# A change to a kernel

A Trainium2 kernel in raw Bass. Each change is traced through the code before it is run; then its result is given, and at the end why.

## The inputs

From the reference program:

~~~python
kernel_name = 'mk_adaln_ffn_d2_seqx_r8_70a462'
~~~

The reference program's inputs, by name, type and shape:

~~~text
x: float32 [128, 32, 256]
itok_B_1_198: int32 [128]
itok_Bx257_0_4111: int32 [128, 257]
itok_B_37_3939: int32 [128]
L0_cond_weights: float32 [200, 32, 32]
L0_ffn_gate_weight: float32 [8, 256]
L0_ffn_gate_lora_A: float32 [16, 256]
L0_ffn_gate_lora_B: float32 [8, 16]
L0_ffn_gate_up_proj: float32 [8, 256, 256]
L0_ffn_down_proj: float32 [8, 128, 256]
L0_ffn_gup_lora_A: float32 [8, 16, 256]
L0_ffn_gup_lora_B: float32 [8, 256, 16]
L0_ffn_down_lora_A: float32 [8, 16, 128]
L0_ffn_down_lora_B: float32 [8, 256, 16]
L1_cond_Wq: float32 [256, 256]
L1_cond_Wk: float32 [128, 256]
L1_cond_Wv: float32 [128, 256]
L1_cond_Wo: float32 [256, 256]
L1_cond_q_norm_scale: float32 [32]
L1_cond_k_norm_scale: float32 [32]
L1_cond_k_blocks: float32 [4112, 4, 16, 32]
L1_cond_v_blocks: float32 [4112, 4, 16, 32]
L1_ffn_w_router: float32 [2, 256]
L1_ffn_w_fc: float32 [2, 1024, 256]
L1_ffn_w_proj: float32 [2, 256, 1024]
~~~

## The kernel

This version passes the check below. Parts that the changes do not touch are left out, as marked.

~~~python
from contextlib import ExitStack
import numpy as np
import concourse.bass as bass
from concourse import mybir
from concourse.alu_op_type import AluOpType as ALU
F32 = mybir.dt.float32
I32 = mybir.dt.int32
ACT = mybir.ActivationFunctionType
AX = mybir.AxisListType
P = 128
B, T, D = 128, 32, 256
NT = B * T // P
BT = P // T
E0, I0, R0 = 8, 128, 16
E1, H1 = 2, 1024
N0 = (2 * B * T + E0 * (P - 1)) // P + 1
N1 = (B * T + E1 * (P - 1)) // P
H, G, HD = 8, 4, 32
KW = G * HD
BLK, NBLK, NPHYS = 16, 257, 4112
WIN = 128
NR = 11
NE = 3
QR = 4
KR = (WIN + T + QR - 1) // QR + 1
NK = QR * KR
OFF = WIN + QR - 2
KP = 64 + KR
RING = 8
KV_LAG = 10
NG = B // 8
NH = H + G
RW = D + 2
QK = NH * HD
SCALE = 256.0 ** -0.5
EPS = 1e-6
BIG = 65536.0
TWO_PI = 2 * np.pi
# ... lines 39 to 41 left out
def constants():
    at, cols, n = {}, [], 0
    p = np.arange(P)
    def put(name, a):
        nonlocal n
        a = np.broadcast_to(np.asarray(a, np.float32), (P, np.shape(a)[-1]))
        at[name] = (n, n + a.shape[1])
        cols.append(a)
        n += a.shape[1]
# ... lines 51 to 63 left out
    put("quad", np.tile(np.arange(QR), NR)[None, :])
# ... lines 65 to 71 left out
class Chain:
    def __init__(self, eng, sem):
        self.eng, self.sem, self.base, self.n = eng, sem, 0, 0
    def mark(self, ins):
        self.n += 1
        ins.then_inc(self.sem, 1)
    def join(self):
        self.eng.wait_ge(self.sem, self.base + self.n)
    def link(self, ins):
        self.mark(ins)
        self.join()
    def enter(self, k, per_round):
        self.start = self.base + self.n
        self.base, self.n, self.per_round = self.start + k * per_round, 0, per_round
    def leave(self, rounds):
        assert self.n == self.per_round, (self.n, self.per_round)
        self.base, self.n = self.start + rounds * self.per_round, 0
class Step:
    def __init__(self, s, r, q, n, unroll, full):
        self.s, self.r, self.q, self.n, self.unroll, self.full = s, r, q, n, unroll, full
    def has(self, off):
        return self.full or 0 <= self.s + off < self.n
    def slot(self, off=0):
        return (self.q + off) % self.unroll
    def turn(self, off=0):
        return self.r + (self.q + off) // self.unroll
def skewed(eng, n, unroll, lead, lag, chain=None, per_round=0):
    rounds = (n - lead - lag) // unroll
    for s in range(-lead, lag):
        yield Step(s, s // unroll, s % unroll, n, unroll, False)
    with eng.Fori(0, rounds) as k:
        if chain:
            chain.enter(k, per_round)
        for u in range(lag, lag + unroll):
            yield Step(k * unroll + u, k + u // unroll, u % unroll, n, unroll, True)
        if chain:
            chain.leave(rounds)
    for s in range(lag + rounds * unroll, n + lag):
        yield Step(s, s // unroll, s % unroll, n, unroll, False)
def unrolled(n, unroll, lead, lag):
    for s in range(-lead, n + lag):
        yield Step(s, s // unroll, s % unroll, n, unroll, False)
def wait(eng, sem, value):
    if isinstance(value, int):
        if value <= 0:
            return
    else:
        assert value.min_val >= 1, value.min_val
    eng.wait_ge(sem, value)
def col(ap, i, n=1):
    return ap[:, bass.ds(i, n)]
def build(nc, at, x, kv_lens, table, cond, consts, cond_w, gate_t, gate_a, gate_bt, gup, down, gup_a, gup_bt,
          down_a, down_bt, wqkv, wo, norm_scale, cache, router1, fc, proj, out):
    with ExitStack() as ctx:
        def sb(name, shape, dt=F32):
            return ctx.enter_context(nc.sbuf_tensor(name, shape, dt))
        def dram(name, shape, dt=F32):
            return nc.dram_tensor(name, shape, dt, kind="Internal").ap()
        def sem(name):
            return ctx.enter_context(nc.semaphore(name))
        def sems(name, n):
            return [sem(f"{name}{i}") for i in range(n)]
        bank = [ctx.enter_context(nc.psum_tensor(f"bank{i}", [P, 512], F32)) for i in range(8)]
# ... lines 135 to 139 left out
        slots1 = dram("slots1_in", [N1 * P, RW])
# ... lines 141 to 144 left out
        experts = sb("experts", [P, 8192])
        kvring = sb("kvring", [P, 8192])
        work = sb("work", [P, 10240])
# ... lines 148 to 173 left out
        te0 = sb("te0", [P, 80], I32)
        te1 = sb("te1", [P, 80], I32)
        def c(name):
            a, b = at[name]
            return cst[:, a:b]
        ident = c("ident")
        s_const, s_int, s_lora, s_exp0, s_w, s_exp1 = (sem(n) for n in (
            "const_in", "ints_in", "lora_in", "experts0_in", "weights_in", "experts1_in"))
        s_cond = sem("conditions_in")
        s_cwg, s_cww, s_zero, s_zw, s_zw1 = (sem(n) for n in (
            "condw_gathered", "condw_written", "zeroed", "zeros0_written", "zeros1_written"))
        s_dv, s_ac = sem("dve_chain"), sem("act_chain")
        s_diag, s_er, s_cmp, s_cnt, s_turn, s_turned, s_idx = (sem(n) for n in (
            "diag_ready", "entry_rows_ready", "entry_compare_ready", "later_writers_counted", "turn_ready",
            "turned", "indices_ready"))
        s_blk, s_gate, s_gatec, s_ang, s_rope = (sem(n) for n in (
            "entry_blocks_ready", "gate_delta_ready", "gate_folded", "angles_ready", "rope_ready"))
        s_stg, s_stw = sem("block_staged"), sem("blocks_copied")
        s_fold, s_folded = sem("lora_product_ready"), sem("lora_folded")
        block = ctx.enter_context(nc.Block())
        xt = [work[:, k * 256:k * 256 + 256] for k in range(4)]
        bd = kvring[:, 0:NT * P]
        yt = [work[:, 1536 + k * 256:1792 + k * 256] for k in range(4)]
        scratch = work[:, 2560:10240]
        s1_in = sems("x_and_condw_in", 4)
        s1_bd, s1_bd0, s1_yt, s1_y, s1_ytc, s1_yc, s1_lg, s1_lgc = (sem(n) for n in (
            "blockdiag_in", "blockdiag_zeroed", "y_turned_ready", "y_ready", "y_turned_copied", "y_copied", "logits_ready", "logits_copied"))
        s_oh, s_rank, s_slot, s_m, s_me = (sem(n) for n in (
            "onehot_ready", "ranks_ready", "slots_ready", "margin_ready", "margin_exp_ready"))
        s_sc0, s_sc1 = sem("rows_scattered0"), sem("rows_scattered1")
        xs = [work[:, k * 256:k * 256 + 256] for k in range(4)]
        xst = [work[:, 1024 + k * 256:1280 + k * 256] for k in range(2)]
# ... lines 206 to 208 left out
        os_ = [work[:, 2304 + k * 256:2560 + k * 256] for k in range(4)]
        s2_in, s2_out = sems("slot_tile_in", 4), sems("slot_tile_stored", 4)
        s2_t, s2_tc, s2_g, s2_sg, s2_a, s2_ta, s2_tac, s2_d, s2_dc = (sem("l0_" + n) for n in (
            "turned", "turned_copied", "gate_up", "silu", "hidden", "hidden_turned", "hidden_turned_copied",
            "down", "down_copied"))
        gbank = [bank[2], bank[3], bank[6], bank[7]]
# ... lines 215 to 222 left out
        ms, sd, rinv = ([work[:, 9216 + k * 32 + j * 16:9228 + k * 32 + j * 16] for j in range(2)] for k in range(3))
        s3_og, s3_x, s3_st, s3_sc = sems("experts_out_in", 4), sems("x_in", 4), sems("x1_stored", 4), sems("kv_scattered", 4)
        s3_c, s3_t, s3_tc, s3_q, s3_sq, s3_v, s3_ms, s3_sd, s3_xn, s3_qk, s3_tq, s3_tqc = (sem("qkv_" + n) for n in (
            "combined", "turned", "turned_copied", "projected", "squared", "v_copied", "mean_square", "root",
            "normed", "roped", "q_turned", "q_turned_copied"))
        pbank = [bank[2], bank[3], bank[6], bank[7]]
# ... lines 229 to 237 left out
        qb = [cosine[:, k * 256:k * 256 + 256] for k in range(2)]
        junk = [sine[:, k * 256:k * 256 + 256] for k in range(2)]
        wdiff = wr1[:, 0:D]
        kbank, sbank, tbank, vbank = bank[0], [bank[1:3], bank[3:5]], bank[5], bank[6:8]
        s4_in = sems("kv_rows_in", RING)
        s4_qb = sems("att_q_in", 2)
        s4_pen = sems("att_penalty_in", 4)
        s4_rr = sem("att_ranks_read")
        (s4_kt, s4_ktc, s4_s, s4_ttr, s4_ex, s4_ri, s4_pn, s4_tp, s4_tpc, s4_pv,
         s4_oc, s4_w, s4_wc) = (sem("att_" + n) for n in (
             "k_turned", "k_turned_copied", "scores", "masked",
             "exp", "recip", "probs", "probs_turned", "probs_turned_copied", "pv", "o_copied", "projected",
             "projected_copied"))
        ys = [work[:, k * RW:k * RW + RW] for k in range(4)]
        yst = [work[:, 1032 + k * 256:1288 + k * 256] for k in range(2)]
        half = [work[:, 1544 + k * 512:2056 + k * 512] for k in range(2)]
        lk = [work[:, 2568 + k * 512:3080 + k * 512] for k in range(2)]
        av = [work[:, 3592 + k * 512:4104 + k * 512] for k in range(2)]
        avt = [work[:, 4616 + k * 512:5128 + k * 512] for k in range(2)]
        x1g = [work[:, 5640 + k * 256:5896 + k * 256] for k in range(2)]
        res = [work[:, 6152 + k * 256:6408 + k * 256] for k in range(2)]
        meta = [work[:, 6664 + k * 2:6666 + k * 2] for k in range(4)]
        ew = [work[:, 6672 + k:6673 + k] for k in range(2)]
        wt = [work[:, 6674 + k:6675 + k] for k in range(2)]
        s6_in, s6_x, s6_st = sems("slot1_tile_in", 4), sems("x1_gathered", 2), sems("result_scattered", 2)
        s6_t, s6_tc, s6_f, s6_h, s6_l, s6_a, s6_ta, s6_tac, s6_p, s6_r, s6_m, s6_e, s6_w = (sem("l1_" + n) for n in (
            "turned", "turned_copied", "fc", "halved", "leaky", "squared", "hidden_turned", "hidden_turned_copied",
            "proj", "result", "token_copied", "margin_exp", "weight"))
        gup_v = experts[:, 0:E0 * 512]
        down_v = experts[:, E0 * 512:E0 * 768]
        fc_v = experts[:, 0:E1 * 2048]
        proj_v = experts[:, E1 * 2048:E1 * 4096]
        lora_gup_a, lora_gup_b = qt[0:R0, 0:2048], qt[0:R0, 2048:4096]
        lora_down_a, lora_down_b = qt[0:R0, 4096:5120], qt[0:R0, 5120:7168]
        copies_blocks = copies.rearrange("(b k r) f -> k b (r f)", k=NE, r=BLK)
        cache_blocks = cache.rearrange("(n r) f -> n (r f)", r=BLK)
        cache_quads = cache.rearrange("(n r) f -> n (r f)", r=QR)
        copies_quads = copies.rearrange("(n r) f -> n (r f)", r=QR)
        block_buffer = kvring[:, 4096:8192]
        cw_buffer = rows[:, 0:T * T]
        diag = scratch[:, 5376:5888]
        later = scratch[:, 6272:6272 + NE * NE * B]
        covers = index_work[:, 256:304]
        dest_b = index_work[:, 320:448]
        quad_row = index_work[:, 448:448 + QR * NR]
        in_pair = [scratch[:, 256 + w * P:256 + w * P + P] for w in range(2)]
        onehot0, onehot1 = route[:, 1024:1280], route[:, 1024:1024 + 2 * E1]
        def stage3_drained(eng):
            eng.wait_ge(s3_tq, NT)
            for k in range(4):
                eng.wait_ge(s3_st[k], 16 * NT // 4)
                eng.wait_ge(s3_sc[k], 16 * NT // 4)
        @block.sync
        def _(sp):
            sp.dma_start(cond_i[:], cond).then_inc(s_cond, 16)
            sp.dma_start(kv_i[:], kv_lens).then_inc(s_int, 16)
            sp.dma_start(cst[:], consts).then_inc(s_const, 16)
            sp.dma_start(table_i[:], table).then_inc(s_int, 16)
            sp.dma_start(gate_sb[:], gate_t).then_inc(s_w, 16)
            sp.dma_start(gate_a_sb[:], gate_a).then_inc(s_w, 16)
            sp.dma_start(gate_bt_sb[:], gate_bt).then_inc(s_w, 16)
            sp.wait_ge(s_cwg, 16)
            sp.dma_start(cw_dram.rearrange("(b c) d -> b (c d)", b=B), cw_buffer).then_inc(s_cww, 16)
            sp.wait_ge(s_cww, 16)
            sp.wait_ge(s1_bd0, 1)
            for j in range(BT):
                sp.dma_start(bd[T * j:T * j + T, :].rearrange("c (i d) -> c i d", i=NT)[:, :, T * j:T * j + T],
                             cw_dram.rearrange("(i j c) d -> j c i d", j=BT, c=T)[j]).then_inc(s1_bd, 16)
            for st in skewed(sp, NT, 4, 0, 4):
                if not st.has(0):
                    continue
                wait(sp, s1_y, st.s - 3)
                sp.dma_start(xt[st.q], x[bass.ds(st.s * P, P), :]).then_inc(s1_in[st.q], 16)
            sp.wait_ge(s_sc0, 16 * 2 * NT)
            for st in skewed(sp, N0, 4, 3, 9):
                if st.has(3):
                    wait(sp, s2_t, st.s)
                    sp.dma_start(xs[st.slot(3)], slots0[bass.ds((st.s + 3) * P, P), :]).then_inc(s2_in[st.slot(3)], 16)
                if st.has(-8):
                    sp.wait_ge(s2_dc, st.s - 7)
                    sp.dma_start(slots0_out[bass.ds((st.s - 8) * P, P), :], os_[st.slot(-8)]).then_inc(
                        s2_out[st.slot(-8)], 16)
            sp.wait_ge(s2_d, N0)
            sp.dma_start(fc_v, fc).then_inc(s_exp1, 16)
            sp.dma_start(proj_v, proj).then_inc(s_exp1, 16)
            for k in range(4):
                sp.wait_ge(s2_out[k], 16 * ((N0 + 3 - k) // 4))
            for st in skewed(sp, NT, 4, 3, 5):
                if st.has(3):
                    wait(sp, s3_c, st.s)
                    sp.dma_start(xr[st.slot(3)], x[bass.ds((st.s + 3) * P, P), :]).then_inc(s3_x[st.slot(3)], 16)
                if st.has(-1):
                    sp.wait_ge(s3_c, st.s)
                    sp.dma_start(x1_dram[bass.ds((st.s - 1) * P, P), :], x1s[st.slot(-1)]).then_inc(
                        s3_st[st.slot(-1)], 16)
            stage3_drained(sp)
            sp.wait_ge(s3_tqc, NT)
            for b in range(B):
                if b % BT == 0:
                    tile = b // BT
                    wait(sp, s4_s, BT * (tile - 1))
                    sp.dma_start(qb[tile % 2], qt[:, tile * 256:tile * 256 + 256]).then_inc(s4_qb[tile % 2], 16)
                offset = nc.s_assert_within(sp.value_load(offset_i[0:1, b:b + 1]), 0, OFF,
                                            skip_runtime_bounds_check_because="offsets lie in the table")
                wait(sp, s4_ttr, 2 * (b - 3))
                sp.dma_start(pen[b % 4], c("window")[:, bass.ds(offset, NK)]).then_inc(s4_pen[b % 4], 16)
            sp.wait_ge(s_sc1, 16 * NT)
            for i in range(N1):
                wait(sp, s6_t, i - 3)
                wait(sp, s6_m, i - 3)
                sp.dma_start(ys[i % 4], slots1[i * P:i * P + P, :]).then_inc(s6_in[i % 4], 16)
            for k in range(2):
                sp.wait_ge(s6_st[k], 16 * ((N1 + 1 - k) // 2))
        @block.gpsimd
        def _(pool):
            def gather(dst, src, index, done, bound=None):
                kw = {} if bound is None else {"bounds_check": bound, "oob_is_err": False}
                pool.indirect_dma_start(dst, None, src, bass.IndirectOffsetOnAxis(ap=index, axis=0), **kw).then_inc(done, 16)
            def scatter(dst, src, index, done, bound=None):
                kw = {} if bound is None else {"bounds_check": bound, "oob_is_err": False}
                pool.indirect_dma_start(dst, bass.IndirectOffsetOnAxis(ap=index, axis=0), src, None, **kw).then_inc(done, 16)
            pool.wait_ge(s_cond, 16)
            gather(cw_buffer, cond_w.rearrange("s c d -> s (c d)"), cond_i[:, 0:1], s_cwg)
            pool.wait_ge(s_slot, 1)
            pool.wait_ge(s1_yc, NT)
            pool.wait_ge(s_zw, 16 * (NT // 4))
            for i in range(NT):
                for j in range(2):
                    scatter(slots0, rows[:, i * RW:i * RW + D], slot_i[:, j * NT + i:j * NT + i + 1], s_sc0)
# ... lines 367 to 375 left out
            def cached(i):
                wait(pool, s4_pv, 2 * (i - RING + 1))
                gather(kv[i % RING], cache_quads, read_i[:, i:i + 1], s4_in[i % RING], NPHYS * BLK // QR - 1)
            def written(i):
                pool.wait_ge(s4_in[i % RING], 32 * (i // RING) + 16)
                gather(kv[i % RING], copies_quads, read_i[:, B // 2 + i:B // 2 + i + 1], s4_in[i % RING], NE * B * BLK // QR - 1)
# ... lines 382 to 399 left out
            def scatter_tile(i):
                pool.wait_ge(s_slot, i // 2 + 2)
                pool.wait_ge(s4_wc, i + 1)
                scatter(slots1, rows[:, i * RW:i * RW + RW], slot_i[:, 2 * NT + i:2 * NT + i + 1], s_sc1)
            stage3_drained(pool)
            pool.wait_ge(s3_tqc, NT)
# ... lines 406 to 417 left out
            token = lambda i: meta[i % 4][:, 0:1].bitcast(I32)
            for i in range(-2, N1):
                m = i + 2
                if m < N1:
                    pool.wait_ge(s6_in[m % 4], 16 * (m // 4) + 16)
                    wait(pool, s6_e, m - 3)
                    wait(pool, s6_st[m % 2], 16 * (m // 2 - 1))
                    pool.tensor_copy(meta[m % 4].bitcast(I32), ys[m % 4][:, D:RW].bitcast(I32)).then_inc(s6_m, 1)
                if 0 <= i + 1 < N1:
                    pool.wait_ge(s6_m, i + 2)
                    wait(pool, s6_r, i)
                    gather(x1g[(i + 1) % 2], x1_dram, token(i + 1), s6_x[(i + 1) % 2], B * T - 1)
                if i >= 0:
                    pool.wait_ge(s6_r, i + 1)
                    scatter(out, res[i % 2], token(i), s6_st[i % 2], B * T - 1)
        @block.scalar
        def _(act):
# ... lines 435 to 450 left out
            NZ = N0 * 4 // NT
            for st in skewed(act, NT, 4, 0, 0):
                if st.q == 0:
                    act.dma_start(slot_tiles(slots0)[:, bass.ds(st.turn() * NZ, NZ), :],
                                  zeros[:, None, :].broadcast_to([P, NZ, D])).then_inc(s_zw, 16)
                act.wait_ge(s1_y, st.s + 1)
                act.activation(col(rows, st.s * RW, D), bank[st.q % 2][:, 0:D], ACT.Copy).then_inc(s1_yc, 1)
            act.wait_ge(s_m, 1)
            act.activation(weight[:, NT:2 * NT], weight[:, NT:2 * NT], ACT.Exp).then_inc(s_me, 1)
            act.dma_start(slot_tiles(slots1), fill1[:, None, :].broadcast_to([P, N1, RW])).then_inc(s_zw1, 16)
            act.wait_ge(s_ang, 1)
            act.activation(sine[:], sine[:], ACT.Sin).then_inc(s_rope, 1)
            act.activation(cosine[:], cosine[:], ACT.Sin).then_inc(s_rope, 1)
            for st in skewed(act, N0, 4, 3, 5):
                if st.has(0):
                    q = st.q % 2
# ... lines 467 to 469 left out
                if st.has(-3):
# ... lines 471 to 473 left out
                    act.activation(hat[q], bank[4 + q][:, 0:P], ACT.Copy).then_inc(s2_tac, 1)
            for st in skewed(act, NT, 4, 2, 6):
                if st.has(1):
                    q = st.slot(1) % 2
# ... lines 478 to 498 left out
            stage3_drained(act)
            for st in skewed(act, B, 8, 5, 12):
                if st.has(-3):
                    q = st.slot(-3) % 2
# ... lines 503 to 517 left out
                    for g in range(2):
                        act.activation(pr[q][:, g * NK:g * NK + NK], sc[q][:, g * NK:g * NK + NK], ACT.Exp,
                                       bias=mn[q][:, g:g + 1], scale=-1.0, accum_out=sm[q][:, g:g + 1]).then_inc(s4_ex, 1)
            for st in skewed(act, 2 * N1, 8, 3, 2):
                if st.q % 2 == 1 and st.has(3):
                    tile, tile_slot, t = 4 * st.turn(3) + st.slot(3) // 2, st.slot(3) // 2, st.slot(3) // 2 % 2
                    act.wait_ge(s6_t, tile + 1)
                    wait(act, s6_f, 2 * tile - 2)
                    act.activation(yst[t], bank[7 * t][:, 0:D], ACT.Copy).then_inc(s6_tc, 1)
                    act.wait_ge(s6_m, tile + 1)
                    wait(act, s6_w, tile - 1)
                    act.activation(ew[t], meta[tile_slot][:, 1:2], ACT.Exp).then_inc(s6_e, 1)
                if st.has(2):
                    h = st.s + 2
                    act.wait_ge(s6_f, h + 1)
                    wait(act, s6_l, h - 1)
                    act.activation(half[st.slot(2) % 2], bank[1 + st.slot(2) % 2][:, :], ACT.Copy, scale=0.5).then_inc(s6_h, 1)
                    act.wait_ge(s6_l, h + 1)
                    wait(act, s6_ta, h - 1)
                    act.activation(av[st.slot(2) % 2], lk[st.slot(2) % 2], ACT.Square).then_inc(s6_a, 1)
        @block.tensor
        def _(pe):
            pe.wait_ge(s_const, 16)
            pe.wait_ge(s_w, 16 * 7)
            for h in range(2):
                mm = pe.matmul(bank[3][:, h * E0:h * E0 + E0], gate_a_sb[:, h * P:h * P + P], gate_bt_sb[:, :],
                               start=True, stop=True)
            mm.then_inc(s_gate, 1)
            pe.wait_ge(s1_bd, 16 * BT)
            pe.wait_ge(s_gatec, 1)
            for st in unrolled(NT, 4, 2, 3):
                if st.has(2):
                    q, tile = st.slot(2), st.s + 2
                    pe.wait_ge(s1_in[q], 16 * st.turn(2) + 16)
                    wait(pe, s1_yc, tile - 1)
                    pe.matmul(bank[q % 2][:, 0:D], bd[:, tile * P:tile * P + P], xt[q], start=True, stop=True).then_inc(s1_y, 1)
                if st.has(0):
                    pe.wait_ge(s1_yc, st.s + 1)
                    wait(pe, s1_ytc, st.s - 1)
                    for h in range(2):
                        mm = pe.transpose(bank[2 + st.q % 2][:, h * P:h * P + P],
                                          rows[:, st.s * RW + h * P:st.s * RW + h * P + P], ident)
                    mm.then_inc(s1_yt, 1)
                if st.has(-2):
# ... lines 562 to 568 left out
            def ranks(onehot, n, turn):
                pe.wait_ge(s_oh, turn)
                pe.matmul(bank[6][:, 0:n], c("before"), onehot, start=True, stop=True)
                pe.matmul(bank[7][:, 0:n], c("ones"), onehot, start=True, stop=True).then_inc(s_rank, 1)
# ... lines 573 to 591 left out
            pe.wait_ge(s_turn, 1)
            pe.transpose(bank[2][:, 0:P], dest_b, ident)
            for w in range(2):
                pe.matmul(bank[2][:, P + w * B // 2:P + (w + 1) * B // 2], in_pair[w], c("couple"), start=True, stop=True)
            pe.matmul(bank[2][:, 3 * P:4 * P], c("ones"), diag[:, 0:P], start=True, stop=True).then_inc(s_turned, 1)
            pe.wait_ge(s_idx, 1)
            def expert_of(te, tile, n):
                v = pe.value_load(te[0:1, bass.ds(tile, 1)])
                return nc.s_assert_within(v, 0, n - 1, skip_runtime_bounds_check_because="tile experts are clamped")
            tile_experts = {}
            for st in unrolled(N0, 4, 3, 6):
                if st.has(-4):
                    q = st.slot(-4) % 2
                    weights = down_v[:, bass.ds(tile_experts.pop(st.s - 4) * 256, 256)]
                    pe.wait_ge(s2_tac, st.s - 3)
                    pe.wait_ge(s2_tc, min(st.s + 2, N0))
                    wait(pe, s2_dc, st.s - 5)
                    pe.matmul(bank[st.q % 2][:, D:2 * D], hat[q], weights, start=True, stop=True).then_inc(s2_d, 1)
                if st.has(1):
                    q = st.slot(1)
                    expert = tile_experts[st.s + 1] = expert_of(te0, st.s + 1, E0)
                    weights = [gup_v[:, h * 256:][:, bass.ds(expert * 512, 256)] for h in range(2)]
                    pe.wait_ge(s2_tc, st.s + 2)
                    wait(pe, s2_a, st.s - 2)
                    for h in range(2):
                        mm = pe.matmul(gbank[q][:, 0:256], xst[q % 2][:, h * P:h * P + P], weights[h],
                                       start=(h == 0), stop=(h == 1))
                    mm.then_inc(s2_g, 1)
# ... lines 620 to 626 left out
                if st.has(-2):
                    q = st.q % 2
                    pe.wait_ge(s2_a, st.s - 1)
                    wait(pe, s2_tac, st.s - 3)
                    pe.transpose(bank[4 + q][:, 0:P], ha[q], ident).then_inc(s2_ta, 1)
            for st in skewed(pe, NT, 4, 2, 6):
                if st.has(0):
# ... lines 634 to 640 left out
                if st.has(-4):
# ... lines 642 to 644 left out
                    for h in range(2):
                        mm = pe.transpose(bank[4 + q % 2][:, h * P:h * P + P], qkv[q][:, h * P:h * P + P], ident)
                    mm.then_inc(s3_tq, 1)
                if st.has(2):
# ... lines 649 to 651 left out
                    for h in range(2):
                        mm = pe.transpose(bank[q % 2][:, h * P:h * P + P], x1s[q][:, h * P:h * P + P], ident)
                    mm.then_inc(s3_t, 1)
            stage3_drained(pe)
            pe.wait_ge(s3_tqc, NT)
            def group_ranks(g):
                pe.wait_ge(s_oh, g + 2)
                pe.matmul(kbank[:, 448:448 + 2 * E1], c("before"), onehot1, start=True, stop=False)
                pe.matmul(kbank[:, 448 + E1:448 + 2 * E1], c("ones"), onehot1[:, 0:E1], start=False, stop=True)
                for i in range(2):
                    mm = pe.matmul(kbank[:, 464:464 + E1], c("ones"), onehot1[:, i * E1:i * E1 + E1],
                                   start=(i == 0), stop=(i == 1))
                mm.then_inc(s_rank, 1)
            for st in skewed(pe, B, 16, 4, 19):
                if st.q % 2 == 0 and st.has(4):
                    q, pair = st.slot(4), 8 * st.turn(4) + st.slot(4) // 2
# ... lines 668 to 673 left out
                    for r in range(QR):
                        mm = pe.transpose(kbank[:, r * KP:r * KP + KP], kv[q // 2][0:KP, r * 256:r * 256 + KW], ident[0:KP, 0:KP])
                    mm.then_inc(s4_kt, 1)
                elif st.q % 8 == 2 and st.has(-18):
# ... lines 678 to 700 left out
                if st.has(-2):
# ... lines 702 to 707 left out
                        wait(pe, s4_wc, 4 * st.turn(-3) + st.slot(-3) // 4 - 1)
                    for r in range(QR):
                        mm = pe.transpose(tbank[0:KP, r * P:r * P + P],
                                          pn[couple][:, (q % 2) * 512 + r * P:(q % 2) * 512 + r * P + KP], ident)
                    mm.then_inc(s4_tp, 1)
                if st.has(-3):
                    q, t, tile = st.slot(-3), st.slot(-3) // 4 % 2, 4 * st.turn(-3) + st.slot(-3) // 4
                    if not st.has(-2):
                        pe.wait_ge(s4_tpc, st.s - 2)
                        pe.wait_ge(s4_pv, st.s - 3)
                    for r in range(QR):
                        for g in range(2):
                            for j in range(2):
                                p0, k0 = HD * (2 * ((q + j) % 2) + g), 64 * j
                                mm = pe.matmul(vbank[t][p0:p0 + HD, 0:D].rearrange("p (h b t) -> p b h t", h=2, b=BT)[:, q % 4 - q % 2 + j, :, :],
                                               kv[q // 2][k0:k0 + KR, r * 256 + KW + p0:r * 256 + KW + p0 + HD],
                                               pt[q % 2][k0:k0 + KR, r * P + 64 * g:r * P + 64 * g + 64], start=(r == 0), stop=(r == QR - 1))
                    mm.then_inc(s4_pv, 1)
            pe.wait_ge(s_exp1, 32)
            pe.wait_ge(s_slot, NG + 2)
            for st in skewed(pe, 2 * N1, 8, 4, 4):
                if st.has(2):
                    n, t, tile = st.slot(2) % 2, st.slot(2) // 2 % 2, 4 * st.turn(2) + st.slot(2) // 2
                    if n == 0:
                        fc_expert = expert_of(te1, tile, E1) * 2048
                    weights = [fc_v[:, h * H1 + n * 512:][:, bass.ds(fc_expert, 512)] for h in range(2)]
                    pe.wait_ge(s6_tc, tile + 1)
                    wait(pe, s6_l, st.s + 1)
                    for h in range(2):
                        mm = pe.matmul(bank[1 + n][:, :], yst[t][:, h * P:h * P + P],
                                       weights[h], start=(h == 0), stop=(h == 1))
                    mm.then_inc(s6_f, 1)
                if st.has(0):
                    n, t, tile = st.q % 2, st.q // 2 % 2, 4 * st.turn() + st.q // 2
                    if n == 0:
                        proj_expert = expert_of(te1, tile, E1) * 2048
                    weights = [proj_v[:, (4 * n + k) * D:][:, bass.ds(proj_expert, D)] for k in range(4)]
                    pe.wait_ge(s6_tac, st.s + 1)
                    if n == 0:
                        wait(pe, s6_r, tile - 1)
                    for k in range(4):
                        mm = pe.matmul(bank[5 + t][:, 0:D], avt[n][:, k * P:k * P + P],
                                       weights[k],
                                       start=(n == 0 and k == 0), stop=(n == 1 and k == 3))
                    mm.then_inc(s6_p, 1)
                if st.has(1):
                    n = st.slot(1) % 2
                    pe.wait_ge(s6_a, st.s + 2)
                    wait(pe, s6_tac, st.s)
                    for k in range(4):
                        mm = pe.transpose(bank[3 + n][:, k * P:k * P + P], av[n][:, k * P:k * P + P], ident)
                    mm.then_inc(s6_ta, 1)
                if st.q % 2 == 0 and st.has(4):
                    t, tile = st.slot(4) // 2, 4 * st.turn(4) + st.slot(4) // 2
                    pe.wait_ge(s6_in[t], 16 * st.turn(4) + 16)
                    wait(pe, s6_tc, tile - 1)
                    for h in range(2):
                        mm = pe.transpose(bank[7 * (t % 2)][:, h * P:h * P + P], ys[t][:, h * P:h * P + P], ident)
                    mm.then_inc(s6_t, 1)
        @block.vector
        def _(dve):
            ch = Chain(dve, s_dv)
            link = ch.link
            dve.memset(bd, 0.0).then_inc(s1_bd0, 1)
            dve.memset(fill1[:, 0:D], 0.0)
            dve.memset(fill1[:, D:D + 1].bitcast(I32), int(BIG))
            dve.memset(fill1[:, D + 1:RW], 0.0)
            dve.memset(scratch[:, 7424:7680], 0.0).then_inc(s_zero, 1)
            dve.wait_ge(s_const, 16)
            dve.wait_ge(s_int, 32)
            length, first, last_off = small[:, 0:1], small[:, 2:3], small[:, 4:5]
            slots, blocks, owner = small[:, 8:22], small[:, 24:38], small[:, 40:54]
            link(dve.tensor_copy(length, kv_i[:]))
            link(dve.tensor_scalar(small[:, 1:2], length, 1.0 - WIN, 0.0, ALU.add, ALU.max))
            link(dve.tensor_copy(small_i[:, 0:1], small[:, 1:2]))
            dve.tensor_scalar(small_i[:, 1:2], kv_i[:], 4, None, ALU.arith_shift_right)
# ... lines 784 to 798 left out
            for k in range(NE):
                dve.tensor_scalar(diag[:, k * B:k * B + B], ident, blocks[:, k:k + 1], None, ALU.mult)
            dve.tensor_scalar(diag[:, NE * B:], ident, length, None, ALU.mult).then_inc(s_diag, 1)
            dve.wait_ge(s_gate, 1)
            dve.scalar_tensor_tensor(out=gate_sb[:], in0=bank[3][:, 0:2 * E0], scalar=2.0, in1=gate_sb[:],
                                     op0=ALU.mult, op1=ALU.add).then_inc(s_gatec, 1)
            for st in skewed(dve, NT, 4, 0, 4):
                if st.has(0):
                    dve.wait_ge(s1_yt, st.s + 1)
# ... lines 808 to 812 left out
            def by_expert(ap, n):
                return ap.rearrange("p (i e) -> p i e", e=n)
            def spread(ap, n):
                return ap[:, :, None].broadcast_to([P, NT, n])
# ... lines 817 to 820 left out
            def best(logits, onehot, top):
                link(dve.tensor_reduce(top, by_expert(logits, E0), AX.X, ALU.max))
                link(dve.tensor_tensor(by_expert(b_eq, E0), by_expert(logits, E0), spread(top, E0), ALU.is_equal))
                link(dve.tensor_tensor(by_expert(b_eq, E0), by_expert(b_eq, E0), rev, ALU.mult))
                link(dve.tensor_reduce(b_small[:, 96:128], by_expert(b_eq, E0), AX.X, ALU.max))
                link(dve.tensor_tensor(by_expert(onehot, E0), rev, spread(b_small[:, 96:128], E0), ALU.is_equal))
# ... lines 827 to 854 left out
            def pick(onehot, n, dst):
                link(dve.tensor_tensor(b_prod[:, 0:NT * n], onehot, b_slot[:, 0:NT * n], ALU.mult))
                link(dve.tensor_reduce(b_small[:, 64:96], by_expert(b_prod[:, 0:NT * n], n), AX.X, ALU.add))
                return dve.tensor_copy(dst, b_small[:, 64:96])
            slots_of(E0, 1, te0)
            link(pick(b_first, E0, slot_i[:, 0:NT]))
            pick(b_second, E0, slot_i[:, NT:2 * NT]).then_inc(s_slot, 1)
            dve.wait_ge(s_me, 1)
            link(dve.tensor_scalar(weight[:, 0:NT], weight[:, NT:2 * NT], 1.0, None, ALU.add))
# ... lines 864 to 935 left out
            link(dve.tensor_scalar(small[:, 7:8], small[:, 7:8], float(OFF), None, ALU.add))
            dve.tensor_scalar(diag[:, 0:P], ident, small[:, 7:8], None, ALU.mult).then_inc(s_turn, 1)
            dve.wait_ge(s_turned, 1)
            tokrow = index_work[:, 80:112]
# ... lines 940 to 949 left out
            ang, turns = route[:, 0:512], route[:, 512:1024]
            dve.wait_ge(s_slot, 1)
            link(dve.tensor_tensor(ang.rearrange("p (i f) -> p i f", f=16), tokpos[:, :, None].broadcast_to([P, NT, 16]),
                                   c("freq")[:, None, :].broadcast_to([P, NT, 16]), ALU.mult))
# ... lines 954 to 1037 left out
            link(dve.memset(counts, 0.0))
            for st in skewed(dve, B, 8, 4, 19, ch, 6):
                if st.has(1):
                    q = st.slot(1) % 2
# ... lines 1042 to 1051 left out
                if st.q == 2 and st.has(-18):
                    g = st.turn(-18)
                    dve.wait_ge(s_rank, g + 2)
                    ranks1 = by_expert(kbank[:, 448:448 + 2 * E1], E1)
                    link(dve.tensor_tensor(by_expert(placed, E1), ranks1, counts[:, None, :].broadcast_to([P, 2, E1]), ALU.add))
                    dve.tensor_tensor(counts, counts, kbank[:, 464:464 + E1], ALU.add).then_inc(s4_rr, 1)
                    link(dve.tensor_tensor(placed, placed, onehot1, ALU.mult))
                    at0, at1 = by_expert(placed, E1)[:, :, 0], by_expert(placed, E1)[:, :, 1]
                    link(dve.scalar_tensor_tensor(out=where, in0=by_expert(onehot1, E1)[:, :, 1], scalar=float(N1 * P - 1),
                                                  in1=at0, op0=ALU.mult, op1=ALU.add))
                    link(dve.tensor_tensor(where, where, at1, ALU.subtract))
                    dve.tensor_copy(col(slot_i, 2 * NT + g * 2, 2), where).then_inc(s_slot, 1)
                if st.has(1):
                    q = st.slot(1) % 2
# ... lines 1066 to 1079 left out
                if st.q == 0 and st.has(-16):
                    g = st.turn(-16)
                    oh1 = by_expert(onehot1, E1)
                    margin = col(margins, g * 2, 2)
                    ch.join()
# ... lines 1085 to 1088 left out
                if st.has(3):
                    q = st.slot(3) % 2
                    wait(dve, s4_ex, 2 * (st.s + 2))
                    dve.wait_ge(s4_s, st.s + 4)
                    dve.wait_ge(s4_pen[st.slot(3) % 4], 16 * (2 * st.turn(3) + st.slot(3) // 4) + 16)
                    dve.memset(guard[:, q:q + 1], 0.0)
                    for g in range(2):
                        dve.tensor_tensor_reduce(sc[q][:, g * NK:g * NK + NK], sbank[q][g][:, 0:NK], pen[st.slot(3) % 4],
                                                 1.0, 3e38, ALU.add, ALU.min, mn[q][:, g:g + 1]).then_inc(s4_ttr, 1)
            dve.wait_ge(s_slot, NG + 1)
            link(dve.tensor_scalar(b_small[:, 56:57], counts[:, 0:1], 1.0 / P, None, ALU.mult))
            dve.tensor_scalar(te1[:], c("tileno"), b_small[:, 56:57], None, ALU.is_ge).then_inc(s_slot, 1)
            for st in skewed(dve, 2 * N1, 4, 3, 4, ch, 2):
                if st.has(2):
                    q = st.slot(2) % 2
                    dve.wait_ge(s6_h, st.s + 3)
                    wait(dve, s6_a, st.s + 1)
                    dve.tensor_tensor(lk[q], bank[1 + q][:, :], half[q], ALU.max).then_inc(s6_l, 1)
                if st.has(1):
                    q = st.slot(1) % 2
                    dve.wait_ge(s6_ta, st.s + 2)
                    wait(dve, s6_p, st.s)
                    dve.tensor_copy(avt[q], bank[3 + q][:, :]).then_inc(s6_tac, 1)
                if st.q % 2 == 0 and st.has(0):
                    t, tile = st.q // 2, 2 * st.r + st.q // 2
                    dve.wait_ge(s6_e, tile + 1)
                    link(dve.tensor_scalar(wt[t], ew[t], 1.0, None, ALU.add))
                    dve.reciprocal(wt[t], wt[t]).then_inc(s6_w, 1)
                if st.q % 2 == 1 and st.has(0):
                    t, tile = st.q // 2, 2 * st.r + st.q // 2
                    dve.wait_ge(s6_p, st.s + 1)
                    dve.wait_ge(s6_x[t], 16 * st.r + 16)
                    wait(dve, s6_st[t], 16 * st.r)
                    dve.wait_ge(s6_w, tile + 1)
                    dve.scalar_tensor_tensor(out=res[t], in0=bank[5 + t][:, 0:D], scalar=wt[t], in1=x1g[t],
                                             op0=ALU.mult, op1=ALU.add).then_inc(s6_r, 1)
def kernel(**inputs):
    import concourse.bacc as bacc
    from concourse.bass_utils import run_bass_kernel_spmd as run
    a = {k: np.asarray(v) for k, v in inputs.items()}
    def halves(w):
        return w.reshape(-1, P, w.shape[-1]).transpose(1, 0, 2).reshape(P, -1)
# ... lines 1131 to 1136 left out
    arrays = {
# ... lines 1138 to 1155 left out
        "cache": cache,
        "router1": np.broadcast_to(a["L1_ffn_w_router"].reshape(1, -1), (P, E1 * D)),
        "fc": a["L1_ffn_w_fc"].transpose(0, 2, 1).reshape(E1, 2, P, H1).transpose(2, 0, 1, 3).reshape(P, -1),
        "proj": a["L1_ffn_w_proj"].transpose(0, 2, 1).reshape(E1, H1 // P, P, D).transpose(2, 0, 1, 3).reshape(P, -1),
    }
    arrays = {k: np.ascontiguousarray(v) for k, v in arrays.items()}
    nc = bacc.Bacc("TRN2", target_bir_lowering=False, num_devices=1)
    args = [nc.dram_tensor(f"in_{k}", v.shape, mybir.dt.from_np(v.dtype), kind="ExternalInput").ap()
            for k, v in arrays.items()]
    out = nc.dram_tensor("out_x", (B * T, D), F32, kind="ExternalOutput").ap()
# ... lines 1166 to 1168 left out
def norm_rows(q_scale, k_scale):
    row = np.concatenate([np.tile(q_scale, H), np.tile(k_scale, G)])
    return np.broadcast_to(row[None, :], (P, QK))
~~~

## The check

Each version is built for the chip and then run in the instruction-level simulator with its race detector on. The run must end, and the outputs must be finite and agree with the reference within bounds. A version can fail by a data race, a semaphore race, a deadlock, NaN or inf, wrong values, a read of memory that it has not written, or a refusal by the build. The simulator fills memory that was never written with NaN and refuses most reads of bytes that still belong to an earlier tile.

## Change 1, to the kernel above

~~~diff
--- before.py
+++ after.py
@@ -253,19 +253,19 @@
         half = [work[:, 1544 + k * 512:2056 + k * 512] for k in range(2)]
         lk = [work[:, 2568 + k * 512:3080 + k * 512] for k in range(2)]
         av = [work[:, 3592 + k * 512:4104 + k * 512] for k in range(2)]
-        avt = [work[:, 4616 + k * 512:5128 + k * 512] for k in range(2)]
         x1g = [work[:, 5640 + k * 256:5896 + k * 256] for k in range(2)]
         res = [work[:, 6152 + k * 256:6408 + k * 256] for k in range(2)]
         meta = [work[:, 6664 + k * 2:6666 + k * 2] for k in range(4)]
         ew = [work[:, 6672 + k:6673 + k] for k in range(2)]
         wt = [work[:, 6674 + k:6675 + k] for k in range(2)]
+        s6_fc = sems("l1_fc_in", 2)
         s6_in, s6_x, s6_st = sems("slot1_tile_in", 4), sems("x1_gathered", 2), sems("result_scattered", 2)
-        s6_t, s6_tc, s6_f, s6_h, s6_l, s6_a, s6_ta, s6_tac, s6_p, s6_r, s6_m, s6_e, s6_w = (sem("l1_" + n) for n in (
-            "turned", "turned_copied", "fc", "halved", "leaky", "squared", "hidden_turned", "hidden_turned_copied",
+        s6_t, s6_tc, s6_f, s6_h, s6_l, s6_a, s6_p, s6_r, s6_m, s6_e, s6_w = (sem("l1_" + n) for n in (
+            "turned", "turned_copied", "fc", "halved", "leaky", "squared",
             "proj", "result", "token_copied", "margin_exp", "weight"))
         gup_v = experts[:, 0:E0 * 512]
         down_v = experts[:, E0 * 512:E0 * 768]
-        fc_v = experts[:, 0:E1 * 2048]
+        fc_s = [experts[:, k * 2048:k * 2048 + 2048] for k in range(2)]
         proj_v = experts[:, E1 * 2048:E1 * 4096]
         lora_gup_a, lora_gup_b = qt[0:R0, 0:2048], qt[0:R0, 2048:4096]
         lora_down_a, lora_down_b = qt[0:R0, 4096:5120], qt[0:R0, 5120:7168]
@@ -318,7 +318,6 @@
                     sp.dma_start(slots0_out[bass.ds((st.s - 8) * P, P), :], os_[st.slot(-8)]).then_inc(
                         s2_out[st.slot(-8)], 16)
             sp.wait_ge(s2_d, N0)
-            sp.dma_start(fc_v, fc).then_inc(s_exp1, 16)
             sp.dma_start(proj_v, proj).then_inc(s_exp1, 16)
             for k in range(4):
                 sp.wait_ge(s2_out[k], 16 * ((N0 + 3 - k) // 4))
@@ -341,11 +340,22 @@
                                             skip_runtime_bounds_check_because="offsets lie in the table")
                 wait(sp, s4_ttr, 2 * (b - 3))
                 sp.dma_start(pen[b % 4], c("window")[:, bass.ds(offset, NK)]).then_inc(s4_pen[b % 4], 16)
+            def fc_weights(tile):
+                expert = nc.s_assert_within(sp.value_load(te1[0:1, tile:tile + 1]), 0, E1 - 1,
+                                            skip_runtime_bounds_check_because="tile experts are clamped")
+                wait(sp, s6_f, 2 * tile - 2)
+                sp.dma_start(fc_s[tile % 2], fc[:, bass.ds(expert * 2048, 2048)]).then_inc(s6_fc[tile % 2], 16)
+            sp.wait_ge(s_slot, NG + 2)
+            for tile in range(2):
+                fc_weights(tile)
             sp.wait_ge(s_sc1, 16 * NT)
-            for i in range(N1):
-                wait(sp, s6_t, i - 3)
-                wait(sp, s6_m, i - 3)
-                sp.dma_start(ys[i % 4], slots1[i * P:i * P + P, :]).then_inc(s6_in[i % 4], 16)
+            for i in range(N1 + 1):
+                if i < N1:
+                    wait(sp, s6_t, i - 3)
+                    wait(sp, s6_m, i - 3)
+                    sp.dma_start(ys[i % 4], slots1[i * P:i * P + P, :]).then_inc(s6_in[i % 4], 16)
+                if 2 <= i - 1 < N1:
+                    fc_weights(i - 1)
             for k in range(2):
                 sp.wait_ge(s6_st[k], 16 * ((N1 + 1 - k) // 2))
         @block.gpsimd
@@ -533,7 +543,7 @@
                     wait(act, s6_l, h - 1)
                     act.activation(half[st.slot(2) % 2], bank[1 + st.slot(2) % 2][:, :], ACT.Copy, scale=0.5).then_inc(s6_h, 1)
                     act.wait_ge(s6_l, h + 1)
-                    wait(act, s6_ta, h - 1)
+                    wait(act, s6_p, h - 1)
                     act.activation(av[st.slot(2) % 2], lk[st.slot(2) % 2], ACT.Square).then_inc(s6_a, 1)
         @block.tensor
         def _(pe):
@@ -723,46 +733,38 @@
                                                kv[q // 2][k0:k0 + KR, r * 256 + KW + p0:r * 256 + KW + p0 + HD],
                                                pt[q % 2][k0:k0 + KR, r * P + 64 * g:r * P + 64 * g + 64], start=(r == 0), stop=(r == QR - 1))
                     mm.then_inc(s4_pv, 1)
-            pe.wait_ge(s_exp1, 32)
+            pe.wait_ge(s_exp1, 16)
             pe.wait_ge(s_slot, NG + 2)
-            for st in skewed(pe, 2 * N1, 8, 4, 4):
+            for st in unrolled(2 * N1, 8, 4, 4):
                 if st.has(2):
-                    n, t, tile = st.slot(2) % 2, st.slot(2) // 2 % 2, 4 * st.turn(2) + st.slot(2) // 2
+                    n, tile = st.slot(2) % 2, (st.s + 2) // 2
+                    pe.wait_ge(s6_tc, tile + 1)
                     if n == 0:
-                        fc_expert = expert_of(te1, tile, E1) * 2048
-                    weights = [fc_v[:, h * H1 + n * 512:][:, bass.ds(fc_expert, 512)] for h in range(2)]
-                    pe.wait_ge(s6_tc, tile + 1)
+                        pe.wait_ge(s6_fc[tile % 2], 16 * (tile // 2) + 16)
                     wait(pe, s6_l, st.s + 1)
-                    for h in range(2):
-                        mm = pe.matmul(bank[1 + n][:, :], yst[t][:, h * P:h * P + P],
-                                       weights[h], start=(h == 0), stop=(h == 1))
+                    for k in range(4):
+                        for h in range(2):
+                            mm = pe.matmul(bank[1 + n][:, k * P:k * P + P], fc_s[tile % 2][:, h * H1 + n * 512 + k * P:h * H1 + n * 512 + k * P + P],
+                                           yst[tile % 2][:, h * P:h * P + P], start=(h == 0), stop=(h == 1))
                     mm.then_inc(s6_f, 1)
                 if st.has(0):
-                    n, t, tile = st.q % 2, st.q // 2 % 2, 4 * st.turn() + st.q // 2
+                    n, tile = st.q % 2, st.s // 2
                     if n == 0:
-                        proj_expert = expert_of(te1, tile, E1) * 2048
-                    weights = [proj_v[:, (4 * n + k) * D:][:, bass.ds(proj_expert, D)] for k in range(4)]
-                    pe.wait_ge(s6_tac, st.s + 1)
+                        expert = expert_of(te1, tile, E1) * 2048
+                    pe.wait_ge(s6_a, st.s + 1)
                     if n == 0:
                         wait(pe, s6_r, tile - 1)
                     for k in range(4):
-                        mm = pe.matmul(bank[5 + t][:, 0:D], avt[n][:, k * P:k * P + P],
-                                       weights[k],
+                        mm = pe.matmul(bank[5 + tile % 2][:, 0:D], av[n][:, k * P:k * P + P],
+                                       proj_v[:, (4 * n + k) * D:][:, bass.ds(expert, D)],
                                        start=(n == 0 and k == 0), stop=(n == 1 and k == 3))
                     mm.then_inc(s6_p, 1)
-                if st.has(1):
-                    n = st.slot(1) % 2
-                    pe.wait_ge(s6_a, st.s + 2)
-                    wait(pe, s6_tac, st.s)
-                    for k in range(4):
-                        mm = pe.transpose(bank[3 + n][:, k * P:k * P + P], av[n][:, k * P:k * P + P], ident)
-                    mm.then_inc(s6_ta, 1)
                 if st.q % 2 == 0 and st.has(4):
-                    t, tile = st.slot(4) // 2, 4 * st.turn(4) + st.slot(4) // 2
-                    pe.wait_ge(s6_in[t], 16 * st.turn(4) + 16)
+                    tile = (st.s + 4) // 2
+                    pe.wait_ge(s6_in[tile % 4], 16 * (tile // 4) + 16)
                     wait(pe, s6_tc, tile - 1)
                     for h in range(2):
-                        mm = pe.transpose(bank[7 * (t % 2)][:, h * P:h * P + P], ys[t][:, h * P:h * P + P], ident)
+                        mm = pe.transpose(bank[7 * (tile % 2)][:, h * P:h * P + P], ys[tile % 4][:, h * P:h * P + P], ident)
                     mm.then_inc(s6_t, 1)
         @block.vector
         def _(dve):
@@ -1104,11 +1106,6 @@
                     dve.wait_ge(s6_h, st.s + 3)
                     wait(dve, s6_a, st.s + 1)
                     dve.tensor_tensor(lk[q], bank[1 + q][:, :], half[q], ALU.max).then_inc(s6_l, 1)
-                if st.has(1):
-                    q = st.slot(1) % 2
-                    dve.wait_ge(s6_ta, st.s + 2)
-                    wait(dve, s6_p, st.s)
-                    dve.tensor_copy(avt[q], bank[3 + q][:, :]).then_inc(s6_tac, 1)
                 if st.q % 2 == 0 and st.has(0):
                     t, tile = st.q // 2, 2 * st.r + st.q // 2
                     dve.wait_ge(s6_e, tile + 1)
~~~

### Trace

1. Hunks in order, with N1 = 4350 // 128 + 1 = 34 tiles, 68 halves, NG = 16.
- Views: `avt` goes; `s6_fc` (2 semaphores) comes; `s6_ta` and `s6_tac` go; `fc_v` becomes `fc_s`, two 2048-column slots in `experts[:, 0:4096]`.
- sync, early: the load of all of `fc` goes, leaving one increment of 16 on `s_exp1`.
- sync, late: `fc_weights(tile)` reads `te1` and loads one expert into `fc_s[tile % 2]`. The loop now runs over N1 + 1 trips.
- scalar: the wait before `av` becomes `wait(act, s6_p, h - 1)`.
- tensor: `s_exp1` wait is 16; the loop is `unrolled`; fc operands swap roles into banks 1 and 2; proj reads `av`; the transposes into banks 3 and 4 go.
- vector: the copy into `avt` goes.

2. Is the swapped product the right one? `yst[t]` holds, at columns h*P, the [D chunk h, token] transpose from bank 0 or 7. The stationary operand `fc_s[tile % 2][:, h * H1 + n * 512 + k * P : ...]` is [D chunk h, 128 hidden]. Since matmul gives lhsT.T @ rhs, the output is [hidden, token], summed over h. The array `fc` is transposed to (P, E1, 2, H1), so expert e starts at 2048e, chunk h at 1024h, and hidden at n*512 + k*128. Indices match. Bank 1+n then carries four blocks of hidden chunk 4n+k by token.

3. The old proj used `avt[n][:, k*P...]`, the transpose of token-by-hidden, as [hidden, token]. Now `av[n]` has that layout directly. Halving, max and square are elementwise over [P, 512], so layout does not matter to them. `proj_v[:, (4 * n + k) * D:]` plus expert*2048 is hidden chunk 4n+k. The shapes are [128,128] against [128,256]; output is [token, D], as before.

4. Do four groups in one bank spoil each other? For k=0 the order is h=0 start, h=1 stop, then k=1 starts. The Trainium skill's PSUM page says a first matmul clears bits over the bank, not data, and only a group still open loses its sum. Here each group ends before the next starts, so every block keeps its value. The proj group stays open from n=0 to n=1 in bank 5+t, while the fc and transposes between them write bank 2 and bank 0 or 7. For odd t it is bank 6, also distinct. No clearing reaches it.

5. Who fills `fc_s` before its first read, and is the old content dead? The loads of tiles 0 and 1 follow `sp.wait_ge(s2_d, N0)`, and the last down matmul comes after every gate-up matmul on the tensor queue. The removed load wrote the same columns at that earlier point and its data survived to this stage. `te1` is written by the vector instruction that brings `s_slot` to NG+2 = 18, and sync has `sp.wait_ge(s_slot, NG + 2)` first. Its columns 0..33 lie inside 80. The expert is 0 or 1, so the DRAM slice ends at most at 4096, the width of `fc`.

6. Slot reuse: tile 2 waits `s6_f >= 2`, which means halves 0 and 1, tile 0, are done. Tile 17 waits 32, halves 0..31, tiles through 15; slot 1 was last read by tile 15. Tile 33 waits 64, tiles through 31. Matmuls complete in program order, so the last matmul's increment covers the earlier ones. Exact at each trip.

7. Can one `s6_fc` semaphore be met by mixed DMAs? Tensor waits `16 * (tile // 2) + 16`: tile 0 gives 16, tile 2 gives 32, tile 33 gives 272 on semaphore 1 (17 loads of 16). The load of tile 2 is issued only after `s6_f` 2, which required tensor to pass its wait for tile 0. Hence never two in flight on one semaphore. Half n=1 relies on the wait made at n=0 of the same tile.

8. `av` reuse: half h overwrites `av[h % 2]`, last read by proj half h-2. `s6_p >= h-1` is precisely proj half h-2. Inside the loop h is at least 4, so the minimum of 1 that `wait` asserts holds. Read after write: tensor waits `s6_a >= s+1`, the square of half s. The removed vector wait on `s6_p` protected only `avt`, and the removed `s6_ta` waits guarded only av and bank 3+n; these go with their buffers.

9. Banks 1 and 2: fc half s+2 waits `s6_l >= s+1`, the max of half s. That max waited on `s6_h`, so scalar and vector have both finished reading.

10. Is there a cycle now that scalar waits on proj? At scalar half h the need is proj h-2, issued in tensor step h-2, after fc half h. That fc needs `s6_l` h-1 (half h-2) and `s6_tc` for its tile, copied in scalar step 2*tile-3, before its halves. Proj h-2 needs `s6_a` h-1, the prior half of the same parity. Proj of tile t at n=0 needs `s6_r` t-1, result t-2, done in vector step 2t-3. That step first does the max of half 2t-1, whose fc lies in tensor step 2t-3, before proj half 2t. No edge points forward. At the end, proj half 67 is in step 67 and vector's result 33 waits `s6_p` 68.

11. Does sync block itself? At i = 3 it loads ys tile 3, then waits fc tile 0. At i = k it has loaded ys 0..k and waits fc tile k-3, whose weights came at i = k-2. Tensor before that fc transposes only through tile k-2. Pool, for token copy k-3, first scatters tile k-6, whose result needs fc through tile k-5. All are loaded. At i = 34 only `fc_weights(33)` runs, needing tile 31. The 34 loads end at tile 33, with none missing.

12. The unrolled tensor loop runs s = -4..71. Tile (s+4)//2 goes 0..33 for even s up to 62; its transpose waits `16 * (tile // 4) + 16` on `s6_in[tile % 4]`, matching sync. `expert` is loaded at even s and used again at s+1, with no other load between. In vector, the chain still links twice per four steps (q = 0 and 2), equal to `per_round` 2.

13. `s_exp1` receives 16 and is waited at 16. No printed line still names `avt`, `fc_v`, `s6_ta` or `s6_tac`. The semaphore count is unchanged. Omitted lines cannot be checked for these names, and nothing printed suggests a use.

14. Weighing: the riskiest new access is the overwrite of `fc_s[tile % 2]` while tensor may still read tile-2; `wait(sp, s6_f, 2 * tile - 2)` closes it. Next is `av`, closed by `s6_p >= h-1`. No fault was found, so the forecast is that the version passes.

Verdict before the run: it passes the check (chance of passing: 90 in 100).

### Result

The version passed the check. It also gave the right result on a Trainium2 chip.

## Why change 1 passed

A near version deadlocked:

~~~text
DeadlockException: Deadlock detected!
simulate(): machine quiescent with 29 timeline(s) still parked — deadlock:
  Core 0: DVE waits for PE, PE waits for SP, SP waits for DVE.
  The program has branches, so an instruction said to be still to come may never run.
  Core 0: DVE is stuck at I-13851 (EventSemaphore, just before kernel.py:1096): att_scores (Sem211) is 0 and must be >= 1. PE I-
~~~

From that version to this one:

~~~diff
--- before.py
+++ after.py
@@ -330,12 +330,4 @@
                     sp.dma_start(x1_dram[bass.ds((st.s - 1) * P, P), :], x1s[st.slot(-1)]).then_inc(
                         s3_st[st.slot(-1)], 16)
-            def fc_weights(tile):
-                expert = nc.s_assert_within(sp.value_load(te1[0:1, tile:tile + 1]), 0, E1 - 1,
-                                            skip_runtime_bounds_check_because="tile experts are clamped")
-                wait(sp, s6_f, 2 * tile - 2)
-                sp.dma_start(fc_s[tile % 2], fc[:, bass.ds(expert * 2048, 2048)]).then_inc(s6_fc[tile % 2], 16)
-            sp.wait_ge(s_slot, NG + 2)
-            for tile in range(2):
-                fc_weights(tile)
             stage3_drained(sp)
             sp.wait_ge(s3_tqc, NT)
@@ -349,4 +341,12 @@
                 wait(sp, s4_ttr, 2 * (b - 3))
                 sp.dma_start(pen[b % 4], c("window")[:, bass.ds(offset, NK)]).then_inc(s4_pen[b % 4], 16)
+            def fc_weights(tile):
+                expert = nc.s_assert_within(sp.value_load(te1[0:1, tile:tile + 1]), 0, E1 - 1,
+                                            skip_runtime_bounds_check_because="tile experts are clamped")
+                wait(sp, s6_f, 2 * tile - 2)
+                sp.dma_start(fc_s[tile % 2], fc[:, bass.ds(expert * 2048, 2048)]).then_inc(s6_fc[tile % 2], 16)
+            sp.wait_ge(s_slot, NG + 2)
+            for tile in range(2):
+                fc_weights(tile)
             sp.wait_ge(s_sc1, 16 * NT)
             for i in range(N1 + 1):
~~~

The weak place is where sync waits for `te1`. `sp.wait_ge(s_slot, NG + 2)` needs 18 with NG = 16. Vector gives 1 after layer 0's slots, 16 more inside the attention loop and the last one with `te1`, after that loop.

Attention itself needs sync's `qb` and `pen` loads. The wait therefore holds only because it stands after `for b in range(B)`, when every one of those loads has been issued. The waits inside that loop are on `s4_s` and `s4_ttr`, which attention supplies as it goes. After the loop, nothing needed to reach 18 remains on sync's queue.

The near version puts the same lines before `stage3_drained(sp)`. Its message gives the ring DVE, PE, SP, DVE, with `att_scores` at 0 where 1 is needed, so no score was ever made. SP's wait is likely `s_slot` at 18. PE's wait is likely for a `qb` load, since its lines are left out and the message is cut.

The rule comes from the code: each engine's stream runs its waits in order, so a wait must not precede that engine's own work on which the awaited increment depends.

The trace in hindsight. The forecast was right, but step 1 is false. The code has `N1 = (B * T + E1 * (P - 1)) // P` with no `+ 1`, so N1 = 4350 // 128 = 33 tiles and 66 halves, not 34 and 68.

The end counts built on it are false too. In steps 5 to 7 and 10 to 12 the last tile is 32, not 33. It waits `s6_f >= 62`, tiles through 30, and `s6_fc[0]` at 272, while `s6_fc[1]` ends at 256. The last proj half is 65, the last result waits `s6_p` 66, sync's last trip is i = 33, and the tensor loop runs s = -4..69. The waits are written in terms of N1 and the tile, so the arguments hold with these counts.

Steps 6 to 9 soundly closed the reuse of `fc_s`, `av` and banks 1 and 2. Steps 10 and 11 closed the cycles within the last stage.

The risk that the near version exposes was left open. Step 5 took `sp.wait_ge(s_slot, NG + 2)` only as ordering for the `te1` read, and step 11 asked "Does sync block itself?" only for the `ys` loop. Neither set the wait against the `qb` and `pen` loads that attention needs before vector can reach 18.

The run settles step 13's doubt about names in left-out lines. It also agrees with step 4's account of several closed groups in one bank.

To carry over. When a change adds a wait to an engine's stream, list what the awaited increment depends on, and check that every load this same engine must issue for it comes earlier in its stream, including loads for an earlier stage.
